# A change to a kernel

A Trainium2 kernel in raw Bass. Each change is traced through the code before it is run; then its result is given, and at the end why.

## The inputs

From the reference program:

~~~python
kernel_name = 'mk_macaron_d2_jaxref_r8_201f1c'
~~~

The reference program's inputs, by name, type and shape:

~~~text
L0_attn_hidden_states: float32 [4, 512, 256]
L0_attn_Wq: float32 [256, 1024]
L0_attn_Wk: float32 [256, 1024]
L0_attn_Wv: float32 [256, 256]
L0_attn_Wg: float32 [256, 256]
L0_attn_Wgk0: float32 [256, 16]
L0_attn_Wgk1: float32 [16, 1024]
L0_attn_bgk1: float32 [1024]
L0_attn_g_norm_w: float32 [32]
L0_attn_Wo: float32 [256, 256]
L0_ffn_gate_weight: float32 [64, 256]
L0_ffn_Wg: float32 [64, 176, 256]
L0_ffn_Wu: float32 [64, 176, 256]
L0_ffn_Wd: float32 [64, 256, 176]
L0_ffn_Sg: float32 [352, 256]
L0_ffn_Su: float32 [352, 256]
L0_ffn_Sd: float32 [256, 352]
L1_attn_W_q: float32 [256, 2048]
L1_attn_W_kv_down: float32 [256, 64]
L1_attn_W_kv_up: float32 [64, 2048]
L1_attn_W_o: float32 [2048, 256]
L1_ffn_Wr: float32 [256, 8]
L1_ffn_We: float32 [8, 256, 256]
L1_ffn_be: float32 [8, 256]
~~~

## The kernel

This version passes the check below. Parts that the changes do not touch are left out, as marked.

~~~python
from contextlib import ExitStack
import concourse.bass as bass
from concourse import mybir
ALU = mybir.AluOpType
ACT = mybir.ActivationFunctionType
AX = mybir.AxisListType.X
F32 = mybir.dt.float32
BF16 = mybir.dt.bfloat16
U32 = mybir.dt.uint32
F32R = mybir.dt.float32r
P = 128
B, T, D = 4, 512, 256
N = B * T
NT = N // P
TB = T // P
DC = D // P
# ... lines 17 to 24 left out
GATE_NORM = 16.0
# ... lines 26 to 28 left out
H1, DH, LAT = 16, 128, 64
PAIRS = H1 // 2
class Steps:
    passed = None
    def __init__(self, eng, sem, step, per):
        self.eng, self.sem, self.before, self.per, self.n = eng, sem, step * per, per, 0
# ... lines 35 to 46 left out
        self.nc, self.ctx, self.sems = nc, ctx, {}
    def sb(self, name, shape, dt=F32):
        return self.ctx.enter_context(self.nc.sbuf_tensor("sb_" + name, shape, dt))
    def sem(self, name):
        if name not in self.sems:
            self.sems[name] = self.ctx.enter_context(self.nc.semaphore(name))
        return self.sems[name]
def scoped(nc, ctx):
    def sb(name, shape, dt=F32):
        return ctx.enter_context(nc.sbuf_tensor("sb_" + name, shape, dt))
    def ps(name, shape):
        width = 1
        for m in shape[1:]:
            width *= m
        bank = ctx.enter_context(nc.psum_tensor(name, [P, 512], F32))[0:shape[0], 0:width]
        if len(shape) == 3:
            return bank.rearrange("p (a b) -> p a b", a=shape[1])
        return bank
    return sb, ps
def row_stats(dve, k):
    done = k.sem("row_stats_steps")
    first = 2 * NT * k.norms
    for n in range(NT):
        dve.bn_stats(k.row_raw[:, n, :], k.X[:, n, :]).then_inc(done, 1)
    for n in range(NT):
        dve.wait_ge(done, first + n + 1)
        dve.bn_aggr(k.row_mv[:, n, :], k.row_raw[:, n, :]).then_inc(done, 1)
def row_std(act, k):
    act.wait_ge(k.sem("row_stats_steps"), 2 * NT * (k.norms + 1))
    act.activation(k.row_rstd[:, :], k.row_mv[:, :, 1], ACT.Sqrt, bias=k.eps[:, 0:1]).then_inc(k.sem("row_std_ready"), 1)
def row_rstd(dve, k):
    dve.wait_ge(k.sem("row_std_ready"), k.norms + 1)
    dve.reciprocal(k.row_rstd[:, :], k.row_rstd[:, :]).then_inc(k.sem("row_rstd_ready"), 1)
    dve.wait_ge(k.sem("row_rstd_ready"), k.norms + 1)
def layernorm(dve, k, n, out, ready):
    dve.tensor_scalar(out, k.X[:, n, :], k.row_mv[:, n, 0:1], k.row_rstd[:, bass.ds(n, 1)],
                      ALU.subtract, ALU.mult).then_inc(ready, 1)
def pool_copy(pool, k, out, in_):
    pool.sem_inc(k.sem("passed"), 1)
    return pool.tensor_copy(out, in_)
# ... lines 87 to 157 left out
    stats_done, rstd_ready = k.sem("d_stats_steps"), k.sem("d_rstd_ready")
    xn_ready, xT_raw, xT_ready = k.sem("d_xn_ready"), k.sem("d_xT_psum_ready"), k.sem("d_xT_ready")
    high_ready, low_ready = k.sem("d_xT_high_ready"), k.sem("d_xT_low_ready")
# ... lines 161 to 165 left out
    bias_ready, out_ready, stored = k.sem("d_bias_ready"), k.sem("d_out_ready"), k.sem("d_stored")
    NP = E1 // 2
    with ExitStack() as ctx:
        sb, ps = scoped(nc, ctx)
        we = [sb(f"d{r}_we_{part}", [P, DC, E1, D], F32R) for part in ("high", "low")]
        lnv = [sb(f"d{r}_lnv{u}", [P, 1]) for u in range(2)]
        rstd = [sb(f"d{r}_rstd{u}", [P, 1]) for u in range(2)]
        raw = [sb(f"d{r}_raw{u}", [P, 6]) for u in range(2)]
        mv = [sb(f"d{r}_mv{u}", [P, 2]) for u in range(2)]
        xn = [sb(f"d{r}_xn{u}", [P, D]) for u in range(2)]
        xT = [sb(f"d{r}_xT{u}", [P, DC, P]) for u in range(2)]
        xTs = [[sb(f"d{r}_xT_{part}{u}", [P, DC, P], F32R) for part in ("high", "low")] for u in range(2)]
# ... lines 178 to 199 left out
        def live(n):
            return not isinstance(n, int) or n < NT
# ... lines 202 to 210 left out
            def transposed(n, u):
                g = n + r * NT
                pe.wait_ge(xn_ready, g + 1)
                pe.wait_ge(xT_ready, g + 1)
                pe.wait_ge(high_ready, g + 1)
                for c in range(DC):
                    ins = pe.transpose(ps_x[:, c, :], xn[u][:, c * P:(c + 1) * P], k.ident[:, :])
                ins.then_inc(xT_raw, 1)
# ... lines 219 to 262 left out
            def inverse_deviation(n, u):
                g = n + r * NT
                act.wait_ge(stats_done, (g + 1) * 2)
                s = Steps(act, k.sem("d_ln_steps"), g, 1)
                s.mark(act.activation(lnv[u][:, :], mv[u][:, 1:2], ACT.Ln, bias=k.eps[:, 0:1]))
                s.settle()
                s.close()
                act.activation(rstd[u][:, :], lnv[u][:, :], ACT.Exp, scale=-0.5).then_inc(rstd_ready, 1)
# ... lines 271 to 310 left out
            def statistics(n, u):
                g = n + r * NT
                x = k.X[:, n, :]
                if combine is not None:
                    rows_all_added(dve, k, combine, n)
                s = Steps(dve, stats_done, g, 2)
                dve.sem_inc(s.passed, 1)
                s.mark(dve.bn_stats(raw[u][:, :], x))
                s.settle_apart()
                s.mark(dve.bn_aggr(mv[u][:, :], raw[u][:, :]))
                s.close()
# ... lines 322 to 325 left out
            def normalise(n, u):
                g = n + r * NT
                dve.wait_ge(rstd_ready, g + 1)
                dve.tensor_scalar(xn[u][:, :], k.X[:, n, :], mv[u][:, 0:1], rstd[u][:, 0:1],
                                  ALU.subtract, ALU.mult).then_inc(xn_ready, 1)
# ... lines 331 to 441 left out
def route(nc, k, r):
    raw_loaded, fold_ready, fold_free = k.sem("w_fold_loaded"), k.sem("w_fold_ready"), k.sem("w_fold_free")
    xn_ready, xT_raw, xT_ready = k.sem("r_xn_ready"), k.sem("r_xT_psum_ready"), k.sem("r_xT_ready")
    xn_stored = [k.sem(f"r_xn_stored{u}") for u in range(4)]
    xnT_ready = k.sem("r_xnT_ready")
    logits_ready, nmax_ready, exp_ready = k.sem("r_logits_ready"), k.sem("r_neg_max_ready"), k.sem("r_exp_ready")
# ... lines 448 to 453 left out
    G = 4
    GN = NT // G
    GT = G * P
    with ExitStack() as ctx:
        sb, ps = scoped(nc, ctx)
        xn = [sb(f"r{r}_xn{u}", [P, D]) for u in range(4)]
        xT = [sb(f"r{r}_xT{u}", [P, DC, P]) for u in range(2)]
        xnT = sb(f"r{r}_xnT", [P, DC, N])
        nmax = sb(f"r{r}_nmax", [P, 1])
        ex = sb(f"r{r}_ex", [P, E0])
        esum = sb(f"r{r}_esum", [P, 1])
        rsum = sb(f"r{r}_rsum", [P, 1])
# ... lines 466 to 484 left out
        high = sb(f"r{r}_high", [CAP, E0])
# ... lines 486 to 491 left out
        ps_p = [ps_pp[:, u, :] for u in range(2)]
        ps_t = ps(f"r{r}_ps_t", [P, 2 * E0])
        ps_s = [ps(f"s{r}_ps{which}", [P, GT]) for which in range(2)]
# ... lines 495 to 504 left out
        LAST = NT + G
# ... lines 506 to 512 left out
        def live(m, lag):
            return not isinstance(m, int) or 0 <= m - lag < NT
        def steps(eng, body):
            for m in range(PEEL * G):
                body(m, m % G, m // G - 1)
            with eng.Fori(PEEL, GN) as i:
                for t in range(G):
                    body(i * G + t, t, i - 1)
            for m in range(NT, LAST + 1):
                body(m, m % G, m // G - 1)
        def group(q, lag=0):
# ... lines 524 to 705 left out
                def row_max():
                    if live(m, 2):
                        dve.wait_ge(logits_ready, gm - 1)
                        dve.tensor_reduce(nmax[:, :], ps_r[t % 2][:, :], AX, ALU.max, negate=True)\
                           .then_inc(nmax_ready, 1)
# ... lines 711 to 856 left out
        sb, ps = scoped(nc, ctx)
        index = [sb(f"e{r}_index{u}", [CAP, 1], U32) for u in range(GA)]
        x = [sb(f"e{r}_x{u}", [CAP, D]) for u in range(GA)]
        xT = [sb(f"e{r}_xT{u}", [P, DC, CAP]) for u in range(2)]
# ... lines 861 to 873 left out
        def live(s, lag):
            return not isinstance(s, int) or 0 <= s - lag < E0
# ... lines 876 to 896 left out
                pool.sem_inc(k.sem("passed"), 1)
# ... lines 898 to 971 left out
            def step(s, u):
                g = s + r * E0
                if live(s, 1):
                    v = (u - 1) % 2
                    dve.wait_ge(act_ready, g)
                    if later(s, 3):
                        dve.wait_ge(hT_raw, g - 2)
                    dve.tensor_tensor(h[v][:, :], sg[v][:, :], ps_gu[v][:, M0:2 * M0], ALU.mult).then_inc(h_ready, 1)
                if live(s, 2):
                    v = u % 2
                    dve.wait_ge(hT_raw, g - 1)
                    if later(s, 4):
                        dve.wait_ge(dn_ready, g - 3)
                    dve.tensor_copy(hT[v][:, :, :], ps_h[v][:, :, :]).then_inc(hT_ready, 1)
# ... lines 986 to 992 left out
    pool.sem_inc(k.sem("passed"), 1)
# ... lines 994 to 1010 left out
def linear_attention(nc, k):
    stats_done, lnv_ready, rstd_ready = k.sem("g_stats_steps"), k.sem("g_ln_var_ready"), k.sem("g_rstd_ready")
    A = 3
    HG = H0 // 2
    MID = SUB // 2 - 1
    VW = H0 * DV
    xn_ready, abs_ready, soft_ready = k.sem("g_xn_ready"), k.sem("g_abs_ready"), k.sem("g_softplus_ready")
    cen_ready, edge_ready = k.sem("g_centred_ready"), k.sem("g_edges_ready")
    up_ready, down_ready = k.sem("g_exp_up_ready"), k.sem("g_exp_down_ready")
    sig_ready, v_ready, gw_ready = k.sem("g_sigmoid_ready"), k.sem("g_values_ready"), k.sem("g_gate_ready")
    act_steps, ln_steps, dve_steps, gate_steps, pool_steps = (k.sem("g_exp_steps"), k.sem("g_ln_steps"),
                                                              k.sem("g_state_steps"), k.sem("g_gate_steps"),
                                                              k.sem("g_gw_steps"))
    at_ready, at_masked = k.sem("g_scores_ready"), k.sem("g_scores_masked")
    sm_ready, kv_ready, kv_used = k.sem("g_state_ready"), k.sem("g_kv_ready"), k.sem("g_kv_used")
    o_ready, o_copied, sq_ready, on_ready = (k.sem("g_o_ready"), k.sem("g_o_copied"), k.sem("g_squares_ready"),
                                             k.sem("g_normed_ready"))
    out_ready, out_used = k.sem("g_out_ready"), k.sem("g_out_used")
# ... lines 1029 to 1032 left out
    tr, low_unit, vg_units = [("tr", j) for j in range(TB)], [("low", 0)], [("vg", j) for j in range(TB)]
# ... lines 1034 to 1040 left out
    for stage in (stage_first, stage_round, stage_last):
# ... lines 1042 to 1047 left out
    with ExitStack() as ctx:
        sb, ps = scoped(nc, ctx)
        xn = [sb(f"g_xn{j}", [P, D]) for j in range(TB)]
        xT = sb("g_xT", [P, DC, T])
        low = sb("g_low", [P, T])
# ... lines 1053 to 1064 left out
        at = [sb(f"c0_at{u}", [P, TOPK], U32) for u in range(2)]
        raw = sb("g_raw", [P, TB, 6])
        mv = sb("g_mv", [P, TB, 2])
        ln_var = sb("g_ln_var", [P, TB])
        rstd = sb("g_rstd", [P, TB])
# ... lines 1070 to 1080 left out
        oT = sb("g_oT", [P, 2, P])
        bank = [ps(f"g_bank{a}", [P, 512]) for a in range(A)]
# ... lines 1083 to 1094 left out
        def use(eng, stage, key):
            m = stage[0][key]
            eng.wait_ge(a_ready[m % A], stage[1] + (m // A + 1))
            return bank[m % A]
# ... lines 1099 to 1107 left out
        def _(pe):
            pe.wait_ge(k.sem("w0_loaded"), 16 * 7)
            def take(stage, key):
                m = stage[0][key]
                pe.wait_ge(a_free[m % A], stage[1] + (m // A + 1))
                return bank[m % A]
# ... lines 1114 to 1129 left out
            def gates(stage, heads):
                emptied(pe, stage, ("low", 0))
                for h in heads:
                    to = take(stage, ("z", h))
# ... lines 1134 to 1138 left out
            def values_gates(stage, tiles):
                for j in tiles:
                    to = take(stage, ("vg", j))
# ... lines 1142 to 1145 left out
            def projected(stage, name, weights, heads):
                for h in heads:
                    to = take(stage, (name, h))
# ... lines 1149 to 1152 left out
            def output(b, stage, j):
                pe.wait_ge(on_ready, b * TB + (j + 1))
                to = take(stage, ("o", j))
# ... lines 1156 to 1164 left out
            def recurrence(b, stage, within, after):
                for j in range(TB):
                    tokens = slice(j * P, (j + 1) * P)
                    for half in range(2):
                        pe.wait_ge(at_masked, (b * TB + j) * 2 + (half + 1))
                        for h in range(HG):
                            hh = half * HG + h
# ... lines 1172 to 1174 left out
                    for half in range(2):
                        to = take(stage, ("kt", j, half))
# ... lines 1177 to 1200 left out
            def scaled(stage):
# ... lines 1202 to 1226 left out
        def _(act):
            act.wait_ge(k.sem("w0_loaded"), 16 * 7)
            act.preload_act_table_set("natural_log_exp_and_others")
            def deviations(b):
                act.wait_ge(stats_done, (b + 1) * (2 * TB))
                act.activation(ln_var[:, :], mv[:, :, 1], ACT.Ln,
                               bias=k.eps[:, 0:1]).then_inc(lnv_ready, 1)
                act.wait_ge(lnv_ready, b + 1)
                act.activation(rstd[:, :], ln_var[:, :], ACT.Exp,
                               scale=-0.5).then_inc(rstd_ready, 1)
            def xT_copies(stage):
                for j in range(TB):
                    src = use(act, stage, ("tr", j))
                    act.activation(xT[:, :, j * P:(j + 1) * P], src[:, 0:D].rearrange("p (c t) -> p c t", c=DC),
                                   ACT.Copy).then_inc(freed(stage, ("tr", j)), 1)
            def low_copy(stage):
                src = use(act, stage, ("low", 0))
                act.activation(low[:, :], src[:, :], ACT.Copy).then_inc(freed(stage, ("low", 0)), 1)
            def z_copies(stage, heads):
                for h in heads:
                    src = use(act, stage, ("z", h))
                    act.activation(zm[:, h, :], src[:, :], ACT.Identity, bias=k.bgk1[:, h:h + 1])\
                       .then_inc(freed(stage, ("z", h)), 1)
            def exps(b, half):
                part = za[:, half * HG:(half + 1) * HG, :]
                act.wait_ge(abs_ready, b * 2 + (half + 1))
                act.activation(part, part, ACT.Exp, scale=-1.0).then_inc(act_steps, 1)
            def lns(b, half):
                part = za[:, half * HG:(half + 1) * HG, :]
                act.wait_ge(act_steps, b * 2 + (half + 1))
                act.activation(part, part, ACT.Ln, bias=1.0).then_inc(soft_ready, 1)
            def vg_copies(stage, tiles):
                for j in tiles:
                    src = use(act, stage, ("vg", j))
# ... lines 1261 to 1268 left out
            def decays(b, half):
# ... lines 1270 to 1272 left out
                act.activation(e_all_next[:, hs, :], chunks(zm[:, hs, :])[:, :, :, SUB - 1], ACT.Exp,
                               scale=1.0 / GATE_NORM).then_inc(edge_ready, 1)
# ... lines 1275 to 1278 left out
            def kT_copies(stage, j):
                for half in range(2):
                    src = use(act, stage, ("kt", j, half))
# ... lines 1282 to 1287 left out
            def oT_copy(stage, j):
                src = use(act, stage, ("o", j))
                act.activation(oT[:, :, :], src[:, 0:D].rearrange("p (c t) -> p c t", c=2),
                               ACT.Copy).then_inc(freed(stage, ("o", j)), 1)
# ... lines 1292 to 1345 left out
        def _(pool):
# ... lines 1347 to 1365 left out
            def squares(b, after):
                for j in range(TB):
                    pool.wait_ge(o_copied, b * TB + (j + 2))
                    pool.tensor_tensor(sq[:, :, :], o[j % 2][:, :, :], o[j % 2][:, :, :], ALU.mult).then_inc(sq_ready, 1)
# ... lines 1370 to 1375 left out
            pool.sem_inc(k.sem("c_rows_used"), 2)
# ... lines 1377 to 1386 left out
        def _(dve):
            dve.wait_ge(k.sem("x_loaded"), 16)
            for a in range(A):
                dve.sem_inc(a_free[a], 1)
            dve.sem_inc(at_masked, 2)
            dve.sem_inc(kv_used, 1)
            dve.sem_inc(o_copied, 1)
            dve.sem_inc(out_used, 1)
            def row_statistics(b, j):
                n = b * TB + j
                s = Steps(dve, stats_done, n, 2)
                dve.sem_inc(s.passed, 1)
# ... lines 1399 to 1402 left out
            def prepared(b, m):
                if exists(b):
                    j, part = m // 4, m % 4
# ... lines 1406 to 1411 left out
            def normalise(b):
                dve.wait_ge(rstd_ready, b + 1)
                for j in range(TB):
                    dve.tensor_scalar(xn[j][:, :], k.X[:, b * TB + j, :], mv[:, j, 0:1], rstd[:, j:j + 1],
                                      ALU.subtract, ALU.mult).then_inc(xn_ready, 1)
                dve.wait_ge(xn_ready, (b + 1) * TB)
            def absolute(b, stage, half):
# ... lines 1419 to 1421 left out
                dve.scalar_tensor_tensor(out=za[:, hs, :], in0=zm[:, hs, :], scalar=-1.0, in1=zm[:, hs, :],
                                         op0=ALU.mult, op1=ALU.max).then_inc(abs_ready, 1)
# ... lines 1424 to 1442 left out
            def scale(b, stage, name, first, last):
                assert 4 * TB == 2 * H0
                dst, dec, by = (qp, zm, DK ** -0.5) if name == "q" else (kp, za, 1.0)
                for h in range(first, last):
                    if h % HG == 0:
                        dve.wait_ge(up_ready if name == "q" else down_ready, b * 2 + (h // HG + 1))
                    src = use(dve, stage, (name, h))
                    dve.scalar_tensor_tensor(out=dst[:, h, :], in0=src[:, :], scalar=by, in1=dec[:, h, :],
                                             op0=ALU.mult, op1=ALU.mult).then_inc(freed(stage, (name, h)), 1)
# ... lines 1452 to 1463 left out
            def add_out(b, j):
                dve.wait_ge(out_ready, b * TB + (j + 1))
                x = k.X[:, b * TB + j, :]
                dve.tensor_tensor(x, ps_out[:, :], x, ALU.add).then_inc(out_used, 1)
            def recurrence(b, stage, begin, within, after):
                s = Steps(dve, dve_steps, b, TB * 3)
                for j in range(TB):
                    for half in range(2):
                        dve.wait_ge(at_ready, (b * TB + j) * 2 + (half + 1))
                        dve.tensor_tensor(atm[:, half * HG:(half + 1) * HG, :], ps_at[half][:, :, :],
                                          k.causal[:, :].unsqueeze(1).to_broadcast([P, HG, SUB]),
                                          ALU.mult).then_inc(at_masked, 1)
                    dve.tensor_tensor(state_mid[j % 2][:, :, :], state[:, :, :], over(e_mid[:, :, j], DV),
                                      ALU.mult).then_inc(sm_ready, 1)
# ... lines 1478 to 1482 left out
                    dve.tensor_tensor(kv_dec[:, :, :], ps_kv[:, :, :], over(e_rest[:, :, j], DV),
                                      ALU.mult).then_inc(kv_used, 1)
                    dve.wait_ge(kv_used, b * TB + (j + 2))
                    s.settle()
                    s.mark(dve.tensor_tensor(state[:, :, :], state[:, :, :], kv_dec[:, :, :], ALU.add))
# ... lines 1488 to 1490 left out
                    dve.tensor_reduce(ms[:, :], sq[:, :, :], AX, ALU.add).then_inc(ms_ready, 1)
                    dve.wait_ge(rms_ready, b * TB + (j + 1))
                    s.mark(dve.tensor_tensor(on[j % 2][:, :, :], o[j % 2][:, :, :], over(rms[:, :], DV), ALU.mult))
# ... lines 1494 to 1496 left out
                    dve.tensor_tensor(on[j % 2][:, :, :], on[j % 2][:, :, :],
                                      gw[:, j, :].rearrange("p (h v) -> p h v", h=H0), ALU.mult).then_inc(on_ready, 1)
# ... lines 1499 to 1502 left out
            normalise(0)
            for half in range(2):
                absolute(0, FIRST, half)
            for half in range(2):
                log_gates(0, half)
            scale(0, FIRST, "q", 0, H0)
            edges(0, FIRST)
            nothing = [lambda: None] * TB
            def one_round(b, stage):
                recurrence(b, stage,
                           [lambda: normalise(b + 1), lambda: None, lambda: log_gates(b + 1, 0),
                            lambda: log_gates(b + 1, 1)],
                           [lambda: None, lambda: absolute(b + 1, stage, 0), lambda: None, lambda: None],
                           [lambda: None, lambda: absolute(b + 1, stage, 1), lambda: None, lambda: None])
                add_out(b, TB - 2)
                scale(b + 1, stage, "q", 0, 3)
                add_out(b, TB - 1)
                scale(b + 1, stage, "q", 3, H0)
                edges(b + 1, stage)
            rounds(dve, one_round)
            recurrence(B - 1, FINAL, nothing, nothing, nothing)
# ... lines 1524 to 1751 stand in the diff
        k.wdn = [ctx.enter_context(nc.sbuf_tensor(f"e{r}_wdn{u}", [MH, 2, D], F32)) for u in range(AHEAD)]
        route(nc, k, r)
        routed_experts(nc, k, r)
def macaron(nc, w, out):
    with ExitStack() as ctx:
        k = Kit(nc, ctx)
        Steps.passed = k.sem("passed")
        k.w, k.norms = w, 0
        k.X = k.sb("x", [P, NT, D])
        k.row_raw = k.sb("row_raw", [P, NT, 6])
        k.row_mv = k.sb("row_mv", [P, NT, 2])
        k.row_rstd = k.sb("row_rstd", [P, NT])
        k.gateT = k.sb("gateT", [P, DC, E0])
        k.sguT = k.sb("sguT", [P, DC, 2 * MS])
        k.sdT = k.sb("sdT", [P, 3, D])
        k.wvg = k.sb("wvg", [P, DC, 2 * H0 * DV])
        k.wgk0 = k.sb("wgk0", [P, DC, P])
# ... lines 1769 to 1772 left out
        k.wo0 = k.sb("wo0", [P, DC, D])
# ... lines 1774 to 1776 left out
        k.wkv1 = k.sb("wkv1", [P, DC, 2 * LAT])
        k.be1 = k.sb("be1", [P, D])
        k.absorb = k.sb("absorb", [P, DC, H1 * LAT])
        k.mix = k.sb("mix", [P, PAIRS, D])
        k.ident = k.sb("ident", [P, P])
# ... lines 1782 to 1784 left out
        k.chunk_keep = k.sb("chunk_keep", [P, T])
        k.eps = k.sb("eps", [P, 1])
# ... lines 1787 to 1843 left out
~~~

## The check

Each version is built for the chip and then run in the instruction-level simulator with its race detector on. The run must end, and the outputs must be finite and agree with the reference within bounds. A version can fail by a data race, a semaphore race, a deadlock, NaN or inf, wrong values, a read of memory that it has not written, or a refusal by the build. The simulator fills memory that was never written with NaN and refuses most reads of bytes that still belong to an earlier tile.

## Change 1, to the kernel above

~~~diff
--- before.py
+++ after.py
@@ -1524,228 +1524,352 @@
             add_out(B - 1, TB - 2)
             add_out(B - 1, TB - 1)
 def latent_attention(nc, k):
-    UP = 2 * TB
-    U2 = 2 * UP
-    NU = PAIRS * UP
-    TLAG = 3
-    VLAG = UP + TLAG
-    OLAG = VLAG + UP
-    LAST = NU - UP + OLAG
-    PRE = TB + 2 + PAIRS
-    QB = PRE // 2
-    assert PRE % 2 == 0 and TB % 2 == 0
+    PER = PAIRS * TB
+    NS = B * PER
+    NP = B * PAIRS
+    TLAG, VLAG = 2, 6
+    RING, OSLOTS = 3, PAIRS + 2
+    Q_AT = {1: None, 3: 2, 6: 3, 11: 4, 16: 5, 20: 6, 22: 7, 27: PAIRS, 31: PAIRS + 1}
+    del Q_AT[1]
+    MIX_AT = {8: (0, 0), 9: (0, 1), 13: (1, 0), 14: (1, 1)}
+    TR_AT = {18: 0, 24: 1}
+    LATT_AT, LATK_AT = 29, 1
+    stats_done, ln_steps = k.sem("m_stats_steps"), k.sem("m_ln_steps")
     xn_ready = k.sem("m_xn_ready")
-    bank_ready = [k.sem(f"m_bank_ready{u}") for u in range(2)]
-    bank_free = [k.sem(f"m_bank_free{u}") for u in range(2)]
+    bank_full, bank_free = k.sem("m_bank_full"), k.sem("m_bank_free")
     high_ready = k.sem("m_high_parts_ready")
-    q_staged, s_ready, nmax_ready, p_ready = (k.sem("m_queries_staged"), k.sem("m_scores_ready"),
-                                              k.sem("m_neg_max_ready"), k.sem("m_probs_ready"))
-    scaled, pT_raw, pT_ready = k.sem("m_normalised"), k.sem("m_pT_psum_ready"), k.sem("m_pT_ready")
+    s_ready, nmax_ready, p_ready = k.sem("m_scores_ready"), k.sem("m_neg_max_ready"), k.sem("m_probs_ready")
+    inv_ready, scaled = k.sem("m_inverse_ready"), k.sem("m_normalised")
+    pT_raw = [k.sem(f"m_pT_psum_ready{hh}") for hh in range(2)]
+    pT_ready = [k.sem(f"m_pT_ready{hh}") for hh in range(2)]
     v_ready, o_copied = k.sem("m_values_ready"), k.sem("m_o_copied")
-    out_ready, out_used = k.sem("m_out_ready"), k.sem("m_out_used")
-    inv_steps = k.sem("m_inverse_steps")
-    TR, LATT, LATK, Q = 0, TB, TB + 1, TB + 2
+    def misc_of(s):
+        b, l = s // PER, s % PER
+        if l == LATK_AT and b > 0:
+            return ("lat", b)
+        if l in Q_AT and b * PAIRS + Q_AT[l] < NP:
+            return ("q", b * PAIRS + Q_AT[l])
+        if l in MIX_AT and b > 0:
+            return ("mix", b - 1, MIX_AT[l][0])
+        if l in TR_AT and b + 1 < B:
+            return ("tr", b + 1, TR_AT[l])
+        if l == LATT_AT and b + 1 < B:
+            return ("latT", b + 1)
+        return None
+    uses = [("tr", 0, 0), ("tr", 0, 1), ("latT", 0), ("q", 0), ("q", 1), ("lat", 0)]
+    for s in range(NS):
+        if misc_of(s) is not None and misc_of(s) not in uses:
+            uses.append(misc_of(s))
+    uses += [("mix", B - 1, half) for half in range(2)]
+    use_at = {key: n for n, key in enumerate(uses)}
+    halves = [key for key in uses if key[0] in ("latT", "q")]
+    high_at = {key: n + 1 for n, key in enumerate(halves)}
     with ExitStack() as ctx:
         sb, ps = scoped(nc, ctx)
-        xn = [sb(f"m_xn{u}", [P, D]) for u in range(2)]
-        xT = sb("m_xT", [P, DC, T])
-        latT = [sb(f"m_latT_{part}", [P, T], F32R) for part in ("high", "low")]
-        lat = sb("m_lat", [P, TB, LAT])
-        qa = sb("m_qa", [P, H1, T], F32R)
-        qs = [sb(f"m_qs{u}", [P, 2, T], F32R) for u in range(2)]
-        nmax = sb("m_nmax", [P, 2])
-        rsum = sb("m_rsum", [P, 4])
-        rinv = sb("m_rinv", [P, 2])
-        prob = [sb(f"m_prob{u}", [P, T]) for u in range(4)]
-        pT = [sb(f"m_pT{u}", [P, 2, TB, T]) for u in range(2)]
-        oT = sb("m_oT", [P, PAIRS, T])
-        bank = [ps(f"m_bank{u}", [P, 512]) for u in range(2)]
-        ps_s = [ps(f"m_ps_s{u}", [P, T]) for u in range(2)]
-        ps_p = [ps(f"m_ps_p{u}", [P, TB, P]) for u in range(2)]
-        ps_v = [ps(f"m_ps_v{u}", [P, T]) for u in range(2)]
+        raw = sb("m_raw", [P, TB, 6])
+        mv = sb("m_mv", [P, 2, TB, 2])
+        ln_var = sb("m_ln_var", [P, TB])
+        rstd = sb("m_rstd", [P, TB])
+        xn = [sb(f"m_xn{j}", [P, D]) for j in range(TB)]
+        xT = [sb(f"m_xT{u}", [P, DC, T]) for u in range(2)]
+        latT = [[sb(f"m_latT_{part}{u}", [P, T], F32R) for part in ("high", "low")] for u in range(2)]
+        lat = [sb(f"m_lat{u}", [P, TB, LAT]) for u in range(2)]
+        qa = [sb(f"m_qa{u}", [P, 2, T], F32R) for u in range(RING)]
+        nmax = [sb(f"m_nmax{u}", [P, 2]) for u in range(2)]
+        rsum = [sb(f"m_rsum{u}", [P, 2]) for u in range(2)]
+        rinv = [sb(f"m_rinv{u}", [P, 2]) for u in range(2)]
+        prob = [sb(f"m_prob{u}", [P, 2, T]) for u in range(3)]
+        pT = [[sb(f"m_pT{u}_{hh}", [P, TB, T]) for hh in range(2)] for u in range(2)]
+        oT = [sb(f"m_oT{u}", [P, T]) for u in range(OSLOTS)]
+        ps_s = [ctx.enter_context(nc.psum_tensor(f"m_ps_s{u}", [P, 2, T], F32)) for u in range(2)]
+        ps_p = [ps(f"m_ps_p{hh}", [P, TB, P]) for hh in range(2)]
+        ps_v = ps("m_ps_v", [P, T])
+        bank = ps("m_bank", [P, 512])
         block = ctx.enter_context(nc.Block())
-        def live(m, lag):
-            return not isinstance(m, int) or 0 <= m - lag < NU
-        def place(u, lag):
-            w = (u - lag) % U2
-            return w // UP, w % UP // 2, w % 2
-        def steps(eng, body):
-            for m in range(U2):
-                body(m, m, 0)
-            with eng.Fori(1, NU // U2) as i:
-                for u in range(U2):
-                    body(i * U2 + u, u, i)
-            for m in range(NU, LAST + 1):
-                body(m, m - NU, NU // U2)
-        def pair_at(m, u, i, lag):
-            w = u - lag
-            if w % UP or (isinstance(m, int) and not 0 <= m - lag < NU):
-                return None
-            return i * 2 + w // UP
+        def rows_of(hh):
+            return slice(hh * LAT, (hh + 1) * LAT)
         @block.tensor
         def _(pe):
             pe.wait_ge(k.sem("w1_loaded"), 16 * 3)
-            with pe.Fori(0, B) as b:
-                def take(m):
-                    pe.wait_ge(bank_free[m % 2], b * QB + (m // 2 + 1))
-                    return bank[m % 2]
-                for j in range(TB):
-                    pe.wait_ge(xn_ready, b * TB + (j + 1))
-                    to = take(TR + j)
+            def take(key):
+                if use_at[key]:
+                    pe.wait_ge(bank_free, use_at[key])
+            def transposed(b, half):
+                take(("tr", b, half))
+                for j in (2 * half, 2 * half + 1):
+                    pe.wait_ge(xn_ready, b * TB + j + 1)
                     for c in range(DC):
-                        ins = pe.transpose(to[:, c * P:(c + 1) * P], xn[j % 2][:, c * P:(c + 1) * P], k.ident[:, :])
-                    ins.then_inc(bank_ready[j % 2], 1)
-                for j in range(TB - 2, TB):
-                    pe.wait_ge(bank_free[j % 2], b * QB + (j // 2 + 2))
-                to = take(LATT)
+                        at = ((j - 2 * half) * DC + c) * P
+                        ins = pe.transpose(bank[:, at:at + P], xn[j][:, c * P:(c + 1) * P], k.ident[:, :])
+                ins.then_inc(bank_full, 1)
+            def latent_columns(b):
+                take(("latT", b))
+                pe.wait_ge(bank_free, use_at[("tr", b, 1)] + 1)
                 for c in range(DC):
-                    ins = pe.matmul(to[:, :], k.wkv1[:, c, :], xT[:, c, :], start=(c == 0), stop=(c == DC - 1))
-                ins.then_inc(bank_ready[LATT % 2], 1)
-                to = take(LATK)
+                    ins = pe.matmul(bank[:, :], k.wkv1[:, c, :], xT[b % 2][:, c, :], start=(c == 0), stop=(c == DC - 1))
+                ins.then_inc(bank_full, 1)
+            def latent_rows(b):
+                take(("lat", b))
                 for j in range(TB):
                     for c in range(DC):
-                        ins = pe.matmul(to[:, j * LAT:(j + 1) * LAT], xT[:, c, j * P:(j + 1) * P], k.wkv1[:, c, 0:LAT],
-                                        start=(c == 0), stop=(c == DC - 1))
-                ins.then_inc(bank_ready[LATK % 2], 1)
+                        ins = pe.matmul(bank[:, j * LAT:(j + 1) * LAT], xT[b % 2][:, c, j * P:(j + 1) * P],
+                                        k.wkv1[:, c, 0:LAT], start=(c == 0), stop=(c == DC - 1))
+                ins.then_inc(bank_full, 1)
+            def queries(pair):
+                b, p = pair // PAIRS, pair % PAIRS
+                take(("q", pair))
+                pe.wait_ge(bank_free, use_at[("tr", b, 1)] + 1)
+                for c in range(DC):
+                    ins = pe.matmul(bank[:, :], k.absorb[:, c, p * P:(p + 1) * P], xT[b % 2][:, c, :],
+                                    start=(c == 0), stop=(c == DC - 1))
+                ins.then_inc(bank_full, 1)
+            def mixed(b, t, to):
+                pe.wait_ge(o_copied, (b + 1) * PAIRS)
                 for p in range(PAIRS):
-                    to = take(Q + p)
-                    for c in range(DC):
-                        ins = pe.matmul(to[:, :], k.absorb[:, c, p * P:(p + 1) * P], xT[:, c, :],
-                                        start=(c == 0), stop=(c == DC - 1))
-                    ins.then_inc(bank_ready[(Q + p) % 2], 1)
-                def step(m, u, i):
-                    g = b * NU + m
-                    if live(m, 0):
-                        par, tile, hh = place(u, 0)
-                        if u % UP == 0:
-                            pe.wait_ge(q_staged, b * PAIRS + i * 2 + (u // UP + 1))
-                        pe.wait_ge(p_ready, g + 1)
-                        query = qs[par][:, hh, tile * P:(tile + 1) * P]
-                        pe.matmul(ps_s[u % 2][:, :], query, latT[0][:, :], start=True, stop=False)
-                        pe.matmul(ps_s[u % 2][:, :], query, latT[1][:, :], start=False, stop=True).then_inc(s_ready, 1)
-                    if live(m, TLAG):
-                        pe.wait_ge(scaled, g - (TLAG - 1))
-                        pe.wait_ge(pT_ready, g - (TLAG - 1))
-                        for t in range(TB):
-                            ins = pe.transpose(ps_p[(u - TLAG) % 2][:, t, :], prob[(u - TLAG) % 4][:, t * P:(t + 1) * P],
-                                               k.ident[:, :])
-                        ins.then_inc(pT_raw, 1)
-                    for part in range(UP):
-                        pair = pair_at(m, u, i, VLAG + part)
-                        if pair is None:
-                            continue
-                        par = place(u, VLAG + part)[0]
-                        half, t = part // TB, part % TB
-                        queries = slice(half * (T // 2), (half + 1) * (T // 2))
-                        if part == 0:
-                            pe.wait_ge(pT_ready, b * NU + pair * UP + (UP + 2))
-                            pe.wait_ge(o_copied, b * PAIRS + pair + 1)
-                        for hh in range(2):
-                            ins = pe.matmul(ps_v[par][hh * LAT:(hh + 1) * LAT, queries], lat[:, t, :],
-                                            pT[par][:, hh, t, queries], start=(t == 0), stop=(t == TB - 1))
-                        if part == UP - 1:
-                            ins.then_inc(v_ready, 1)
-                steps(pe, step)
-                pe.wait_ge(o_copied, b * PAIRS + (PAIRS + 2))
+                    ins = pe.matmul(to, oT[(b * PAIRS + p) % OSLOTS][:, t * P:(t + 1) * P], k.mix[:, p, :],
+                                    start=(p == 0), stop=(p == PAIRS - 1))
+                return ins
+            def scores(s):
+                pair, t = s // TB, s % TB
+                b, q, to = s // PER, qa[pair % RING], ps_s[s % 2]
+                if t == 0:
+                    pe.wait_ge(bank_free, use_at[("q", pair)] + 1)
+                    pe.wait_ge(bank_free, use_at[("latT", b)] + 1)
+                if s >= 2:
+                    pe.wait_ge(p_ready, 2 * (s - 1))
+                cols = slice(t * P, (t + 1) * P)
+                for hh in range(2):
+                    pe.matmul(to[:, hh, :], q[:, hh, cols], latT[b % 2][0][:, :], start=True, stop=False)
+                for hh in range(2):
+                    pe.matmul(to[:, hh, :], q[rows_of(hh), hh, cols], latT[b % 2][1][rows_of(hh), :],
+                              start=False, stop=True).then_inc(s_ready, 1)
+            def probs_transposed(s, hh):
+                pe.wait_ge(scaled, 2 * s + hh + 1)
+                if s:
+                    pe.wait_ge(pT_ready[hh], s)
                 for t in range(TB):
-                    if t >= 2:
-                        pe.wait_ge(out_used, b * TB + (t - 1))
-                    for p in range(PAIRS):
-                        ins = pe.matmul(ps_s[t % 2][:, 0:D], oT[:, p, t * P:(t + 1) * P], k.mix[:, p, :],
-                                        start=(p == 0), stop=(p == PAIRS - 1))
-                    ins.then_inc(out_ready, 1)
+                    ins = pe.transpose(ps_p[hh][:, t, :], prob[s % 3][:, hh, t * P:(t + 1) * P], k.ident[:, :])
+                ins.then_inc(pT_raw[hh], 1)
+            def values(pair, t):
+                if t == 0:
+                    for hh in range(2):
+                        pe.wait_ge(pT_ready[hh], TB * (pair + 1))
+                    pe.wait_ge(bank_free, use_at[("lat", pair // PAIRS)] + 1)
+                    if pair:
+                        pe.wait_ge(o_copied, pair)
+                for hh in range(2):
+                    ins = pe.matmul(ps_v[rows_of(hh), :], lat[pair // PAIRS % 2][:, t, :], pT[pair % 2][hh][:, t, :],
+                                    start=(t == 0), stop=(t == TB - 1))
+                if t == TB - 1:
+                    ins.then_inc(v_ready, 1)
+            transposed(0, 0)
+            transposed(0, 1)
+            latent_columns(0)
+            queries(0)
+            queries(1)
+            latent_rows(0)
+            for s in range(NS + VLAG):
+                b, l = s // PER, s % PER
+                if s < NS:
+                    scores(s)
+                if 0 <= s - TLAG < NS:
+                    probs_transposed(s - TLAG, 0)
+                if s >= VLAG:
+                    values((s - VLAG) // TB, (s - VLAG) % TB)
+                if 0 <= s - TLAG < NS:
+                    probs_transposed(s - TLAG, 1)
+                if s >= NS:
+                    continue
+                if l == LATK_AT and b > 0:
+                    latent_rows(b)
+                if l in Q_AT and b * PAIRS + Q_AT[l] < NP:
+                    queries(b * PAIRS + Q_AT[l])
+                if l in MIX_AT and b > 0:
+                    half, t = MIX_AT[l]
+                    if t == 0:
+                        take(("mix", b - 1, half))
+                    ins = mixed(b - 1, 2 * half + t, bank[:, t * D:(t + 1) * D])
+                    if t == 1:
+                        ins.then_inc(bank_full, 1)
+                if l in TR_AT and b + 1 < B:
+                    transposed(b + 1, TR_AT[l])
+                if l == LATT_AT and b + 1 < B:
+                    latent_columns(b + 1)
+            take(("mix", B - 1, 0))
+            for t in range(2):
+                ins = mixed(B - 1, t, bank[:, t * D:(t + 1) * D])
+            ins.then_inc(bank_full, 1)
+            for t in range(2):
+                ins = mixed(B - 1, 2 + t, ps_s[0][:, 0, t * D:(t + 1) * D])
+            ins.then_inc(bank_full, 1)
         @block.scalar
         def _(act):
-            row_std(act, k)
-            with act.Fori(0, B) as b:
-                def use(m):
-                    act.wait_ge(bank_ready[m % 2], b * QB + (m // 2 + 1))
-                    return bank[m % 2]
-                for j in range(TB):
-                    act.activation(xT[:, :, j * P:(j + 1) * P], use(TR + j)[:, 0:D].rearrange("p (c t) -> p c t", c=DC),
-                                   ACT.Copy).then_inc(bank_free[j % 2], 1)
-                act.activation(latT[0][:, :], use(LATT), ACT.Copy).then_inc(high_ready, 1)
-                act.activation(lat[:, :, :], use(LATK)[:, 0:TB * LAT].rearrange("p (t l) -> p t l", l=LAT),
-                               ACT.Copy).then_inc(bank_free[LATK % 2], 1)
-                for p in range(PAIRS):
-                    src = use(Q + p)
-                    act.activation(qa[0:LAT, 2 * p, :], src[0:LAT, :], ACT.Copy)
-                    act.activation(qa[LAT:P, 2 * p + 1, :], src[LAT:P, :], ACT.Copy).then_inc(high_ready, 1)
-                def step(m, u, i):
-                    g = b * NU + m
-                    if live(m, TLAG):
-                        par, tile, hh = place(u, TLAG)
-                        act.wait_ge(pT_raw, g - (TLAG - 1))
-                        act.activation(pT[par][:, hh, :, tile * P:(tile + 1) * P], ps_p[(u - TLAG) % 2][:, :, :],
-                                       ACT.Copy).then_inc(pT_ready, 1)
-                    if live(m, 0):
-                        act.wait_ge(nmax_ready, g + 1)
-                        act.activation(prob[u % 4][:, :], ps_s[u % 2][:, :], ACT.Exp, bias=nmax[:, u % 2:u % 2 + 1],
-                                       accum_out=rsum[:, u % 4:u % 4 + 1]).then_inc(p_ready, 1)
-                    pair = pair_at(m, u, i, OLAG)
-                    if pair is not None:
-                        act.wait_ge(v_ready, b * PAIRS + pair + 1)
-                        act.activation(oT[:, pair, :], ps_v[place(u, OLAG)[0]][:, :], ACT.Copy).then_inc(o_copied, 1)
-                steps(act, step)
+            act.preload_act_table_set("natural_log_exp_and_others")
+            def full(key):
+                act.wait_ge(bank_full, use_at[key] + 1)
+            def log_variance(b):
+                act.wait_ge(stats_done, (b + 1) * 2 * TB)
+                act.activation(ln_var[:, :], mv[:, b % 2, :, 1], ACT.Ln, bias=k.eps[:, 0:1]).then_inc(ln_steps, 1)
+            def inverse_deviation(b):
+                act.wait_ge(ln_steps, 2 * b + 1)
+                if b:
+                    act.wait_ge(xn_ready, b * TB)
+                act.activation(rstd[:, :], ln_var[:, :], ACT.Exp, scale=-0.5).then_inc(ln_steps, 1)
+            def xT_copy(b, half):
+                full(("tr", b, half))
+                act.activation(xT[b % 2][:, :, 2 * half * P:2 * (half + 1) * P].rearrange("p c (j t) -> p j c t", t=P),
+                               bank[:, :].rearrange("p (j c t) -> p j c t", j=2, c=DC), ACT.Copy).then_inc(bank_free, 1)
+            def latT_high(b):
+                full(("latT", b))
+                act.activation(latT[b % 2][0][:, :], bank[:, :], ACT.Copy).then_inc(high_ready, 1)
+            def q_high(pair):
+                full(("q", pair))
+                if pair >= RING:
+                    act.wait_ge(s_ready, 2 * TB * (pair - RING + 1))
+                for hh in range(2):
+                    ins = act.activation(qa[pair % RING][rows_of(hh), hh, :], bank[rows_of(hh), :], ACT.Copy)
+                ins.then_inc(high_ready, 1)
+            def exps(s):
+                act.wait_ge(nmax_ready, s + 1)
+                for hh in range(2):
+                    if s >= 3:
+                        act.wait_ge(pT_raw[hh], s - 2)
+                    act.activation(prob[s % 3][:, hh, :], ps_s[s % 2][:, hh, :], ACT.Exp, bias=nmax[s % 2][:, hh:hh + 1],
+                                   accum_out=rsum[s % 2][:, hh:hh + 1]).then_inc(p_ready, 1)
+            def pT_copy(s):
+                pair, t = s // TB, s % TB
+                act.wait_ge(pT_raw[1], s + 1)
+                if t == 0 and pair >= 2:
+                    act.wait_ge(v_ready, pair - 1)
+                act.activation(pT[pair % 2][1][:, :, t * P:(t + 1) * P], ps_p[1][:, :, :], ACT.Copy).then_inc(pT_ready[1], 1)
+            log_variance(0)
+            inverse_deviation(0)
+            xT_copy(0, 0)
+            xT_copy(0, 1)
+            latT_high(0)
+            q_high(0)
+            q_high(1)
+            for s in range(NS + TLAG):
+                b, l = s // PER, s % PER
+                if s < NS:
+                    exps(s)
+                if s >= TLAG:
+                    pT_copy(s - TLAG)
+                if s >= NS:
+                    continue
+                if l in Q_AT and b * PAIRS + Q_AT[l] < NP:
+                    q_high(b * PAIRS + Q_AT[l])
+                if l in TR_AT and b + 1 < B:
+                    xT_copy(b + 1, TR_AT[l])
+                if l == LATT_AT and b + 1 < B:
+                    latT_high(b + 1)
+                if l == 9 and b + 1 < B:
+                    log_variance(b + 1)
+                if l == 10 and b + 1 < B:
+                    inverse_deviation(b + 1)
         @block.gpsimd
         def _(pool):
-            for sem in bank_free:
-                pool.sem_inc(sem, 1)
-            for sem in (p_ready, pT_ready, o_copied):
-                pool.sem_inc(sem, 2)
-            with pool.Fori(0, B) as b:
-                def stage(i, par):
-                    pair = i * 2 + par
-                    pool_copy(pool, k, qs[par][:, :, :], qa[:, bass.ds(pair * 2, 2), :].bitcast(F32)).then_inc(q_staged, 1)
-                for par in range(2):
-                    pool.wait_ge(bank_free[(Q + par) % 2], b * QB + ((Q + par) // 2 + 2))
-                    pool.sem_inc(k.sem("passed"), 1)
-                    stage(0, par)
-                for m in range(Q + PAIRS - 2, Q + PAIRS):
-                    pool.wait_ge(bank_free[m % 2], b * QB + (m // 2 + 2))
-                    pool.sem_inc(k.sem("passed"), 1)
-                with pool.Fori(1, PAIRS // 2) as i:
-                    for par in range(2):
-                        pool.wait_ge(s_ready, b * NU + i * U2 + (par - 1) * UP)
-                        pool.sem_inc(k.sem("passed"), 1)
-                        stage(i, par)
+            for s in range(NS):
+                pool.wait_ge(inv_ready, s + 1)
+                for hh in range(2):
+                    part = prob[s % 3][:, hh, :]
+                    pool.tensor_tensor(part, part, rinv[s % 2][:, hh:hh + 1].to_broadcast([P, T]), ALU.mult)\
+                        .then_inc(scaled, 1)
         @block.vector
         def _(dve):
-            row_stats(dve, k)
-            row_rstd(dve, k)
-            with dve.Fori(0, B) as b:
-                for j in range(TB):
-                    if j >= 2:
-                        dve.wait_ge(bank_ready[j % 2], b * QB + j // 2)
-                    layernorm(dve, k, b * TB + j, xn[j % 2][:, :], xn_ready)
-                dve.wait_ge(high_ready, b * (PAIRS + 1) + 1)
-                dve.tensor_tensor(latT[1][:, :], bank[LATT % 2], latT[0][:, :].bitcast(F32),
-                                  ALU.subtract).then_inc(bank_free[LATT % 2], 1)
-                for p in range(PAIRS):
-                    src = bank[(Q + p) % 2]
-                    dve.wait_ge(high_ready, b * (PAIRS + 1) + (p + 2))
-                    dve.tensor_tensor(qa[LAT:P, 2 * p, :], src[0:LAT, :], qa[0:LAT, 2 * p, :].bitcast(F32), ALU.subtract)
-                    dve.tensor_tensor(qa[0:LAT, 2 * p + 1, :], src[LAT:P, :], qa[LAT:P, 2 * p + 1, :].bitcast(F32),
-                                      ALU.subtract).then_inc(bank_free[(Q + p) % 2], 1)
-                def step(m, u, i):
-                    g = b * NU + m
-                    if live(m, 0):
-                        v = slice(u % 2, u % 2 + 1)
-                        dve.wait_ge(s_ready, g + 1)
-                        dve.tensor_reduce(nmax[:, v], ps_s[u % 2][:, :], AX, ALU.max, negate=True).then_inc(nmax_ready, 1)
-                    if live(m, 1):
-                        v, w = (u - 1) % 2, (u - 1) % 4
-                        dve.wait_ge(p_ready, g + 2)
-                        dve.reciprocal(rinv[:, v:v + 1], rsum[:, w:w + 1]).then_inc(inv_steps, 1)
-                        dve.wait_ge(inv_steps, g)
-                        dve.tensor_scalar(prob[w][:, :], prob[w][:, :], rinv[:, v:v + 1], None, ALU.mult)\
-                           .then_inc(scaled, 1)
-                steps(dve, step)
-                for t in range(TB):
-                    x = k.X[:, b * TB + t, :]
-                    dve.wait_ge(out_ready, b * TB + (t + 1))
-                    dve.tensor_tensor(x, ps_s[t % 2][:, 0:D], x, ALU.add).then_inc(out_used, 1)
-    k.norms += 1
+            def full(key):
+                dve.wait_ge(bank_full, use_at[key] + 1)
+            def statistics(b, j):
+                dve.bn_stats(raw[:, j, :], k.X[:, b * TB + j, :]).then_inc(stats_done, 1)
+            def moments(b, j):
+                dve.wait_ge(stats_done, b * 2 * TB + TB + j)
+                dve.bn_aggr(mv[:, b % 2, j, :], raw[:, j, :]).then_inc(stats_done, 1)
+            def normalise(b, j):
+                dve.wait_ge(ln_steps, 2 * b + 2)
+                if b:
+                    dve.wait_ge(bank_full, use_at[("tr", b - 1, j // 2)] + 1)
+                dve.tensor_scalar(xn[j][:, :], k.X[:, b * TB + j, :], mv[:, b % 2, j, 0:1], rstd[:, j:j + 1],
+                                  ALU.subtract, ALU.mult).then_inc(xn_ready, 1)
+            def latT_low(b):
+                dve.wait_ge(high_ready, high_at[("latT", b)])
+                dve.tensor_tensor(latT[b % 2][1][:, :], bank[:, :], latT[b % 2][0][:, :].bitcast(F32),
+                                  ALU.subtract).then_inc(bank_free, 1)
+            def q_low(pair):
+                q = qa[pair % RING]
+                dve.wait_ge(high_ready, high_at[("q", pair)])
+                for hh in range(2):
+                    ins = dve.tensor_tensor(q[rows_of(1 - hh), hh, :], bank[rows_of(hh), :],
+                                            q[rows_of(hh), hh, :].bitcast(F32), ALU.subtract)
+                ins.then_inc(bank_free, 1)
+            def lat_copy(b):
+                full(("lat", b))
+                dve.tensor_copy(lat[b % 2][:, :, :], bank[:, 0:TB * LAT].rearrange("p (t l) -> p t l", l=LAT))\
+                   .then_inc(bank_free, 1)
+            def add_out(b, half):
+                full(("mix", b, half))
+                x = k.X[:, b * TB + 2 * half:b * TB + 2 * half + 2, :]
+                dve.tensor_tensor(x, bank[:, :].rearrange("p (n d) -> p n d", d=D), x, ALU.add).then_inc(bank_free, 1)
+            def inverse(s):
+                dve.wait_ge(p_ready, 2 * (s + 1))
+                if s >= 2:
+                    dve.wait_ge(scaled, 2 * (s - 1))
+                dve.reciprocal(rinv[s % 2][:, :], rsum[s % 2][:, :]).then_inc(inv_ready, 1)
+            def row_max(s):
+                dve.wait_ge(s_ready, 2 * (s + 1))
+                dve.tensor_reduce(nmax[s % 2][:, :], ps_s[s % 2][:, :, :], AX, ALU.max, negate=True).then_inc(nmax_ready, 1)
+            def pT_copy(s):
+                pair, t = s // TB, s % TB
+                dve.wait_ge(pT_raw[0], s + 1)
+                if t == 0 and pair >= 2:
+                    dve.wait_ge(v_ready, pair - 1)
+                dve.tensor_copy(pT[pair % 2][0][:, :, t * P:(t + 1) * P], ps_p[0][:, :, :]).then_inc(pT_ready[0], 1)
+            def oT_copy(pair):
+                dve.wait_ge(v_ready, pair + 1)
+                dve.tensor_copy(oT[pair % OSLOTS][:, :], ps_v[:, :]).then_inc(o_copied, 1)
+            for j in range(TB):
+                statistics(0, j)
+            for j in range(TB):
+                dve.wait_ge(stats_done, TB + j)
+                moments(0, j)
+            for j in range(TB):
+                normalise(0, j)
+            latT_low(0)
+            q_low(0)
+            q_low(1)
+            lat_copy(0)
+            for s in range(NS + VLAG):
+                b, l = s // PER, s % PER
+                if 1 <= s <= NS:
+                    inverse(s - 1)
+                if s < NS:
+                    row_max(s)
+                if 0 <= s - TLAG < NS:
+                    pT_copy(s - TLAG)
+                if s >= VLAG and (s - VLAG) % TB == TB - 1:
+                    oT_copy((s - VLAG) // TB)
+                if s >= NS:
+                    continue
+                before, lb = (s - 1) // PER, (s - 1) % PER
+                if s and lb in Q_AT and before * PAIRS + Q_AT[lb] < NP:
+                    q_low(before * PAIRS + Q_AT[lb])
+                if l == LATT_AT + 1 and b + 1 < B:
+                    latT_low(b + 1)
+                if l == LATK_AT + 1 and b > 0:
+                    lat_copy(b)
+                if l in (10, 15) and b > 0:
+                    add_out(b - 1, l // 15)
+                if b + 1 < B:
+                    if l < TB:
+                        statistics(b + 1, l)
+                    if l == TB:
+                        for j in range(TB):
+                            moments(b + 1, j)
+                    if 12 <= l < 12 + TB:
+                        normalise(b + 1, l - 12)
+            add_out(B - 1, 0)
+            full(("mix", B - 1, 1))
+            x = k.X[:, B * TB - 2:B * TB, :]
+            dve.tensor_tensor(x, ps_s[0][:, 0, :].rearrange("p (n d) -> p n d", d=D), x, ALU.add).then_inc(bank_free, 1)
 def expert_layer(nc, k, r):
     with ExitStack() as ctx:
         k.wgu = [ctx.enter_context(nc.sbuf_tensor(f"e{r}_wgu{u}", [P, DC, 2 * M0], F32)) for u in range(AHEAD)]
~~~

### Trace

1. Hunks in diff order. The diff replaces only `latent_attention`.
 - Constants: PER=32, NS=128, NP=32, TLAG 2, VLAG 6, RING 3, OSLOTS 10, and the schedule tables.
 - Semaphores: one `bank_full`/`bank_free` pair, per-head `pT_raw`/`pT_ready`, `inv_ready`, `ln_steps`, `stats_done`.
 - Buffers: `xT`, `latT`, `lat` doubled, `qa` a ring of 3, `prob` of 3, `oT` of 10.
 - PSUM: `ps_s` two tensors of [P,2,512], `ps_p` 2, `ps_v`, `bank`.
 - PE, ACT, Pool and DVE streams are rewritten and unrolled. Pool now scales the probabilities. DVE normalises through its own statistics.
 - `row_stats`, `row_std`, `row_rstd` and `k.norms += 1` are removed.

2. Space. `ps_s` is 4 KiB per tensor, so 2+2+2+1+1 = 8 banks, exactly the PSUM. SBUF per partition: old xn 2, xT 4, latT 4, lat 1, qa 32, qs 8, prob 8, pT 32, oT 16 is 107 KiB. New 4+8+8+2+12+12+32+20 is 98 KiB plus small tensors. It shrinks. The function's semaphore names go from 18 to 17.

3. Does PE take the shared bank in the order of `uses`? Start: tr0, tr1, latT, q0, q1, lat0, matching the prologue. In a middle batch: lat at l=1, q at 3 and 6, mix 8/9, q 11, mix 13/14, q 16, tr 18, q 20, q 22, tr 24, q 27, latT 29, q 31. PE has one branch per l, and the mix pairs (8,9) and (13,14) have no other bank use between them. Pairs: 8b+2..8b+9, so batch b+1 begins at 8b+10 with no gap. Batch 3 skips pairs 32 and 33 and tr/latT on both sides. Matches.

4. Can different increments meet a `bank_free` wait? ACT frees tr; DVE frees all others. Use n is written only after `pe.wait_ge(bank_free, use_at[key])`, so free n+1 follows free n causally. Only the final mix half skips `take`, and its free follows `add_out(B - 1, 0)` on DVE. The order is total. `bank_full` is incremented only by PE.

5. `high_ready`: ACT increments in the order latT, q0, q1, q2 and so on, later q8 at 27, latT at 29, q9 at 31. `halves` is filtered from `uses`, the same order. DVE reads the bank only after `wait_ge(high_ready, high_at[...])`, so ACT and DVE never read it together. The PSUM collision rule in the Trainium skill's page "PSUM — Partial Sum Buffer" is kept here.

6. Query ring. `q_high` waits `s_ready, 2 * TB * (pair - RING + 1)`. Pair 3 at s=6 needs 8, given by s=3; pair 7 at s=22 needs 40, given by s=19; pair 9 at s=31 needs 56, given by s=27. First use: pair 2 at s=8 against load at 3, pair 7 at 28 against 22. DVE's low part inherits the wait through `high_ready`. All 128 rows of both heads are written: high in rows_of(hh), low in rows_of(1-hh).

7. Scores. The full K=128 matmul gives (high+low)·latT high. The K=64 matmul adds high·latT low; low·low is dropped, which is tiny. Do the different row tiles collide? Head 0's tile at row 0 writes the first bank of `ps_s`, head 1's tile at row 64 the second. Within each bank the preceding matmul uses all rows and overlaps its partner's rows. The Trainium skill's page "TensorE: Matmul & The Clock Gate" states that matmuls start and end in program order, so `s_ready` also counts in order. Each bank has one open group with `start=True` first. It closes.

8. Score buffers. `scores(s)` waits `p_ready` 2(s-1), meaning `exps(s-2)` has finished; s=2 needs 2, s=127 needs 252. `row_max(s)` overwrites `nmax[s % 2]` after `s_ready` 2(s+1), which implies the same. `rsum[s % 2]` is rewritten by `exps(s)` after `nmax_ready` s+1. DVE issues `inverse(s-1)` before `row_max(s)`, so `inverse(s-2)` is done too.

9. Probabilities. Pool waits `inv_ready` s+1; DVE had waited `p_ready` 2(s+1), so both heads and both sums exist. `rinv` reuse waits `scaled` 2(s-1). `prob[s % 3]` is rewritten after `pT_raw[hh]` s-2, the transpose of s-3. Pool touches SBUF only, with equal partitions in and out, so no cross-core read arises. The broadcast `rinv` operand is a stride-0 view of a written column.

10. Transposes and values. `ps_p[hh]` is rewritten after `pT_ready[hh]` ≥ s; head 0 is counted by DVE, head 1 by ACT, separately. The values of pair p start at s=4p+6 and need both counts 4p+4, from copies issued at step 4p+5. `pT[pair % 2]` is overwritten for pair p after `v_ready` p-1, the values of p-2. The two heads of `ps_v` lie in different quadrants, accumulate over four key tiles, and the next pair waits `o_copied`. Layout: `ps_p[:, t, :]` is keys × queries, stored at `[:, t, query tile]`, read as `[:, t, :]`. Right.

11. `oT` with 10 slots: pair 8b+2 overwrites pair 8b-8 at s=32b+17. The last mix of batch b-1 is at 32b+14 on PE, before the values whose `v_ready` releases the copy. `mixed` waits `o_copied` 8b, reached at step 32b+5. It closes.

12. Norm. Batch b: 4 bn_stats and 4 bn_aggr; `moments` waits 8b+4+j, each time covering raw j. ACT Ln waits 8(b+1), Exp waits `ln_steps` 2b+1, DVE waits 2b+2. `rstd` is rewritten after `xn_ready` 4b, `xn[j]` after the previous transposes' `bank_full`. `mv` alternates by batch. The preloaded set holds both exp and ln. `k.eps` served the earlier attention. `xT`'s write covers (j c t) against `bank`'s same order, three free dims.

13. Double buffers `xT`, `latT`, `lat`: batch b+1 writes the half last read by batch b-1, whose PE reads precede the `bank_full` that releases the write. `lat` for b is copied at l=2; values of b start at 32b+6, after `bank_free` for lat.

14. Deadlock? DVE step s: `inverse(s-1)` needs ACT step s-1; `row_max(s)` needs PE's scores(s), needing ACT step s-2; `pT_copy(s-2)` needs PE's transpose(s-2), needing Pool s-2, hence DVE step s-1. ACT's `pT_copy(s-2)` needs PE step s. PE takes: l=11 needs `add_out` at DVE 10; l=16 needs DVE 15; l=31 needs `latT_low` at DVE 30; l=1 needs `q_low` at DVE l=0. Each consumer comes from an earlier step. At step s ACT reads the bank after PE's step s fill. No cycle. `10 // 15` is 0 and `15 // 15` is 1, as meant.

15. Tail. The last mix goes to `ps_s[0][:, 0, :]`, last read by `exps(126)`. PE has passed `scaled` for s=126, which implies `p_ready` 254. `exps(127)` reads `ps_s[1]`. DVE waits `bank_full` of ("mix", 3, 1), the final increment.

16. `k.norms` and `row_stats_steps` advance together, so dropping both is consistent for later calls. Some of the bodies that use `passed` are left out.

17. Weighing: no fault found. The riskiest access is the K=64 float32r matmul at row 64 beside its twin; `to[:, hh, :]` sending each head to its own bank closes it. The remaining risk is a build rule on that form. Forecast: passes.

Verdict before the run: it passes the check (chance of passing: 84 in 100).

### Result

The version passed the check.

## Why change 1 passed

A near version failed with a data race:

~~~text
PsumBankConflict: PSUM bank conflict (core 0): PE WRITE(m_bank) and the earlier DVE READ(m_bank) both use PSUM bank 7, partitions 0-31, and nothing orders them: the earlier instruction is DVE instruction #2151 and engine PE is only synchronized with DVE instructions through #2150.
Prior Instruction I-14593 : DVE TensorTensor wait:S[m_high_parts_ready]>=7 out=[dt.float32r@sb_m_qa2_set+65536:[[1024, 64], [1, 512]]] in=[dt.float32@m_bank_set:[[512, 64], [1, 512]], dt.float32@sb_m_qa2_set:[[1024, 64], [1, 512]]] op=AluOpType.subtract 
[cut]
~~~

From that version to this one:

~~~diff
--- before.py
+++ after.py
@@ -1851,5 +1851,5 @@
                     continue
                 before, lb = (s - 1) // PER, (s - 1) % PER
-                if lb in Q_AT and before * PAIRS + Q_AT[lb] < NP:
+                if s and lb in Q_AT and before * PAIRS + Q_AT[lb] < NP:
                     q_low(before * PAIRS + Q_AT[lb])
                 if l == LATT_AT + 1 and b + 1 < B:
~~~

The fragile place is the single `bank`, whose hand-over rests on one running count: `take` waits `bank_free` at `use_at[key]`, so each use must be freed exactly once.

DVE lowers queries one step late, from `before, lb = (s - 1) // PER, (s - 1) % PER`. At s=0 this gives before=-1 and lb=31, `Q_AT[31]` is 9, and -8+9=1 is below NP. The near version therefore calls `q_low(1)` a second time, adding one `bank_free` increment. `if s and lb in Q_AT` prevents it.

The message names a DVE subtract into `m_qa2` waiting `m_high_parts_ready` >= 7. Counting latT0, q0, q1, q2, q3, q4, q5 gives pair 5, and 5 % 3 = 2. Pair 5 is use 9. The PE write is likely the transpose of `("tr", 1, 0)`, use 10; the second instruction is cut. Its wait for 10 is met by nine genuine frees plus the extra one, so nothing orders it after the reads of use 9. PE is synchronized only through #2150, just before the first of those reads.

The counting rule comes from the code, the conflict from the message; the Trainium skill's PSUM page also forbids two engines on one bank and quadrant at once.

The trace in hindsight. The forecast was right. Steps 3 and 4 decided it, but step 4's "The order is total" was reached without running DVE's delayed guard at s=0, where a second `q_low(1)` would have broken the count; step 14 only placed `q_low` at l=0 of later batches. Step 5 is false in "DVE reads the bank only after `wait_ge(high_ready, high_at[...])`": `lat_copy` and `add_out` read it after `full(...)` on `bank_full`; those uses have no ACT reader, so the conclusion stands. Step 8's claim that `inverse(s-2)` is done rests on DVE issue order. Step 16 leans on left-out bodies. The pass settles, for the build and the simulator, step 17's doubt about the K=64 matmul; the chip was not run.

To carry over. When several users share one buffer through a single running count, count the increments per use, and evaluate any guard built on `s - 1` at s=0, where Python's floor division and modulo give -1 and the last slot.
